# A change to a kernel

A Trainium2 kernel in raw Bass. Each change is traced through the code before it is run; then its result is given, and at the end why.

## The inputs

The reference program's inputs, by name, type and shape:

~~~text
x: float32 [6250, 96]
src: int32 [200000]
dst: int32 [200000]
edge_attr_96: float32 [200000, 96]
L0_gnn_W_edge: float32 [96, 96]
L0_gnn_b_edge: float32 [96]
L0_gnn_eps: float32 []
L0_gnn_W1: float32 [96, 96]
L0_gnn_b1: float32 [96]
L0_gnn_W2: float32 [96, 96]
L0_gnn_b2: float32 [96]
L1_gnn_W: float32 [96, 96]
L1_gnn_b: float32 [96]
~~~

## The kernel

This version passes the check below. Parts that the changes do not touch are left out, as marked.

~~~python
from contextlib import ExitStack
import math
import numpy as np
import concourse.bass as bass
from concourse import mybir
F32 = mybir.dt.float32
F16 = mybir.dt.float16
I16 = mybir.dt.int16
I32 = mybir.dt.int32
ALU = mybir.AluOpType
ACT = mybir.ActivationFunctionType
AX = mybir.AxisListType
P = 128
N = 6250
E = 200000
D = 96
NP = 125
NJ = N // NP
LN_EPS = 1e-5
MSG_EPS = 1e-7
T = 8
CE = T * P
T_END = -(-E // P) % T
NS = 4
RS = 8
IS = 16
NC = -(-E // (CE * NS)) * NS
HC = NC // 2
WIN = 128
WIN_LOG2 = 7
WN = 8
WC = WN * NJ
NB = -(-N // P)
BW = P // WN
BU = 6
FEAT = 5760
NE = 4
HIGH_ON_ACT = (2, 4)
NW2 = 2
NWIN = NB * BW
NPAD = NB * P - 1
NW = NPAD + 1 + WIN
MAXWIN = NW // WIN + 1
NT = NC * T
QT = -(-NT // P)
SC = 12
NSTEP = NC * SC
assert NSTEP > NT + NWIN - 1
GS = 3
GC = SC // GS
CB = 4
PW = 2
NPAIR = NWIN // PW
PB = CB // PW
OB = 4
SB = 392
assert NPAIR == SB and NPAIR % OB == 0
MW = 20
assert MW >= SC + GC + 2
MS = 5
LO_SCALE = 2048.0
P_SCALE = 0.25
COUNT_MAX = 2048.0
JG = 5
NG = NJ // JG
UC = 250
UP = UC // NJ
HB = 4
TH = T // 2
NU = 5
UN = NJ // NU
AU = 7
EVEN = NP // 16 * 16
def gnn_kernel(nc, x, src, dst, tile_src, tile_dst, edge_t, w_edge_t, b_edge, eps,
               w1_t, b1, w2_t, b2, wg, bg, out):
    table0 = nc.dram_tensor("table0", (N, D), F32, kind="Internal").ap()
    table1 = nc.dram_tensor("table1", (N, 2 * D), F32, kind="Internal").ap()
    residual = nc.dram_tensor("residual", (N, D), F32, kind="Internal").ap()
    counts = nc.dram_tensor("counts", (P, NWIN, WC), F16, kind="Internal").ap()
    with ExitStack() as ctx:
        def sb(name, shape, dt=F32):
            return ctx.enter_context(nc.sbuf_tensor(name, shape, dt))
        def sem(name):
            return ctx.enter_context(nc.semaphore(name))
        xs = sb("xs", [NP, NJ, D])
        features_buf = sb("features_buf", [P, NJ * D])
        hs = features_buf[0:NP, :].rearrange("p (j d) -> p j d", d=D)
        planes = sb("planes", [P, 2 * NW])
        acc = planes[0:D, :].rearrange("f (a n) -> f a n", a=2)
        zone = sb("zone", [P, NS * CE + SC * WC // 2])
        rows_buf = sb("rows_buf", [P, BW * WC])
        onehot = sb("onehot", [P, 2, T, WIN])
        onehot_x = sb("onehot_x", [P, T, WIN])
        index = sb("index", [P, IS, T], I32)
        dstf = sb("dstf", [P, NC * T])
        first_bc = sb("first_bc", [P, NC])
        rel_x = sb("rel_x", [P, T])
        win_step = sb("win_step", [P, MAXWIN])
        iota_w = sb("iota_w", [P, WIN])
        iota_c = sb("iota_c", [P, WC], I16)
        ident = sb("ident", [P, P])
        upper = sb("upper", [P, P])
        ones = sb("ones", [P, P])
        ones16 = sb("ones16", [P, P], F16)
        zeros = sb("zeros", [P, WC])
        iota_i = sb("iota_i", [P, P], I32)
        iota_d = sb("iota_d", [P, P], I32)
        iota_ti = sb("iota_ti", [P, QT], I32)
        iota_t = sb("iota_t", [P, QT])
        step_i = sb("step_i", [P, MAXWIN], I32)
        span = sb("span", [P, 2, NC])
        ends = sb("ends", [HC, 2, 2])
        dspan = sb("dspan", [HC, 2])
        ispan = sb("ispan", [HC, 2], I32)
        more_i = sb("more_i", [HC, 2], I32)
        more = sb("more", [HC, 2])
        diag = sb("diag", [HC, 2, HC])
        meta = sb("meta", [1, NC, MW], I32)
        tail = sb("tail", [1, NC + 1, 3], I32)
        ready = sb("ready", [1, NPAIR], I32)
        tstat = sb("tstat", [P, 3, QT])
        tstat_i = sb("tstat_i", [P, 3, QT], I32)
        tile_win = sb("tile_win", [P, 3, QT])
        disorder = sb("disorder", [P, QT])
        bad = sb("bad", [P, 4])
        good = sb("good", [P, 3])
        reach = sb("reach", [P, QT])
        last_win = sb("last_win", [P, QT])
        row_sum = sb("row_sum", [P, NPAIR])
        fast = sb("fast", [1, 1], I32)
        exp_bias = sb("exp_bias", [P, 1])
        wet = sb("wet", [P, D])
        w1s = sb("w1s", [D, D])
        w2s = sb("w2s", [D, D])
        bias2 = sb("bias2", [NP, D])
        wgs = sb("wgs", [D + 1, D])
        b1c = sb("b1c", [D, 1])
# ... lines 138 to 147 left out
        soft = sb("soft", [P, 2, 4, 2 * D])
        rows = rows_buf[:, 0:RS * T * D].rearrange("p (s t d) -> p s t d", s=RS, t=T)
        rows_x = rows_buf[:, 0:NS * T * 2 * D].rearrange("p (s t d) -> p s t d", s=NS, t=T)
        edges = zone[:, 0:NS * CE].rearrange("p (s e) -> p s e", s=NS)
        pair_hot = zone[:, NS * CE:].bitcast(F16).rearrange("p (s c) -> p s c", s=SC)
# ... lines 153 to 167 left out
        after = flat_hot[:, NSTEP // 2 + SB:NSTEP // 2 + SB + P]
# ... lines 169 to 173 left out
        exps, products = scratch[:, 0:NE], scratch[:, NE:NE + NW2]
        units = [slice(u * UN, (u + 1) * UN) for u in range(NU)]
        HJ = NJ // 2
        stage = rows_buf[0:NP, 0:HJ * 2 * D].rearrange("p (j d) -> p j d", d=2 * D)
        uT = rows_buf[0:D, 0:N]
        h1t = zone[0:D + 1, 0:NB * P]
        own = zone[:, FEAT:FEAT + BU * D].rearrange("p (u d) -> p u d", u=BU)
        table16 = planes[:, 0:NJ * 2 * D].bitcast(F16).rearrange("p (j d) -> p j d", j=NJ)
        blocks = [buf.bitcast(F16) for buf in (planes[:, NJ * 2 * D:NJ * 2 * D + BW * WC // 2],
                                               rows_buf[:, 0:BW * WC // 2], rows_buf[:, BW * WC // 2:])]
        ps = ctx.enter_context(nc.psum_tensor("ps", [P, 8, 512], F32))
        ea_ps = ps[:, 0:2, 0:TH * D]
        sum_ps = [ps[0:D, 2 + k, 0:2 * WIN] for k in range(2)]
        count_ps = ps[:, 4:4 + CB, :].rearrange("p b c -> p (b c)")
        iota_ps = [ps[:, 2 + k, 2 * WIN:3 * WIN] for k in range(2)]
        x_in = [sem(f"x_in{u}") for u in range(NU)]
        filled = sem("filled")
        w_in = sem("w_in")
        dst_in = sem("dst_in")
        tile_dst_in = sem("tile_dst_in")
        tile_src_in = sem("tile_src_in")
        iota_ready = sem("iota_ready")
        const_ready = sem("const_ready")
        eps_ready = sem("eps_ready")
        variance = sem("variance")
        deviation = sem("deviation")
        scaled = sem("scaled")
        features = sem("features")
        more_features = sem("more_features")
        bias_row = sem("bias_row")
        bias_added = sem("bias_added")
        table_out = sem("table_out")
        span_ready = sem("span_ready")
        span_turned = sem("span_turned")
        windows_ready = sem("windows_ready")
        meta_ps = sem("meta_ps")
        meta_ready = sem("meta_ready")
        bad_ready = sem("bad_ready")
        bad_ps = sem("bad_ps")
        most_ready = sem("most_ready")
        before_ps = sem("before_ps")
        tail_out = sem("tail_out")
        part_ready = sem("part_ready")
        part_cast = sem("part_cast")
        row_out = sem("row_out")
        mask_ready = sem("mask_ready")
        mask_used = sem("mask_used")
        tile_ps = sem("tile_ps")
        part_ps = sem("part_ps")
        ready_ps = sem("ready_ps")
        part_out = sem("part_out")
        epsp_ready = sem("epsp_ready")
        turned = sem("turned")
        turned_out = sem("turned_out")
        hidden_ps = sem("hidden_ps")
        hidden_out = sem("hidden_out")
        node_ps = sem("node_ps")
        node_out = sem("node_out")
        fast_ready = sem("fast_ready")
        update_ready = sem("update_ready")
        out_done = sem("out_done")
        vchain = sem("vchain")
        gathers_begun = sem("gathers_begun")
        iota_moved = sem("iota_moved")
        index_in = [sem(f"index_in{h}") for h in range(2)]
        edges_in = [sem(f"edges_in{h}") for h in range(2)]
        rows_in = [sem(f"rows_in{u}") for u in range(RS)]
        x_index = [sem(f"x_index{h}") for h in range(2)]
        x_rows = [sem(f"x_rows{u}") for u in range(NS)]
        ea_done = sem("ea_done")
        add_done = sem("add_done")
        msg_done = sem("msg_done")
        onehot_done = sem("onehot_done")
        sum_done = sem("sum_done")
        acc_done = sem("acc_done")
        layer_summed = sem("layer_summed")
        x_first = [sem(f"x_first{l}") for l in range(2)]
        x_onehot = [sem(f"x_onehot{l}") for l in range(2)]
        x_sum = [sem(f"x_sum{l}") for l in range(2)]
        x_acc = [sem(f"x_acc{l}") for l in range(2)]
        row_done = sem("row_done")
        pair_done = sem("pair_done")
        step_done = sem("step_done")
        moved = sem("moved")
        cleared = sem("cleared")
        first_clear = sem("first_clear")
        stored = [sem(f"stored{u}") for u in range(OB)]
        logit_ready = sem("logit_ready")
        exp_ready = sem("exp_ready")
        stage_ready = sem("stage_ready")
        stage_out = sem("stage_out")
        fexp_ready = sem("fexp_ready")
        exp_high = [sem(f"exp_high{k}") for k in range(2)]
        exp_low = sem("exp_low")
        weighted_ready = sem("weighted_ready")
        weighted_high = sem("weighted_high")
        parts_ready = sem("parts_ready")
        general_step = sem("general_step")
        block_in = [sem(f"block_in{u}") for u in range(3)]
        block_ps = sem("block_ps")
        soft_done = sem("soft_done")
        soft_turned = sem("soft_turned")
        soft_step = [sem(f"soft_step{k}") for k in range(6)]
        soft_added = sem("soft_added")
        ones_ready = sem("ones_ready")
        residual_out = sem("residual_out")
        own_out = sem("own_out")
        residual_in = [sem(f"residual_in{u}") for u in range(BU)]
        final_ps = sem("final_ps")
        final_ready = sem("final_ready")
        final_out = [sem(f"final_out{u}") for u in range(BU)]
        def load(engine, row, lo, n, most):
            regs = [engine.alloc_register(engine_name(engine) + f"_reg{k}") for k in range(n)]
            engine.reg_load(regs, row[0:1, bass.ds(lo, n)])
            values = [engine.snap(r, min_val=0, max_val=m) for r, m in zip(regs, most)]
            for r in regs:
                engine.free_register(r)
            return values
        def at_least_zero(engine, value, most):
            reg = engine.alloc_register(engine_name(engine) + "_low")
            engine.reg_alu(reg, value, 0, ALU.max)
            bounded = engine.snap(reg, min_val=0, max_val=most)
            engine.free_register(reg)
            return bounded
        names = [0]
        def engine_name(engine):
            names[0] += 1
            return f"meta{names[0]}"
        flat_meta = meta[:, :, :].rearrange("a c m -> a (c m)")
        flat_tail = tail[:, :, :].rearrange("a c m -> a (c m)")
        def by_column(buf):
            return buf.rearrange("f (p j) -> f j p", j=NJ)
        def turned_group(dest, g):
            return [(by_column(dest)[:, g * JG + j0:g * JG + j0 + n, :],
                     ps[0:D, 2 * (g % 2) + b, 0:n * P].rearrange("f (j p) -> f j p", p=P)[:, :, 0:NP])
                    for b, j0, n in ((0, 0, 4), (1, 4, 1))]
        def fast_of(engine):
            engine.wait_ge(fast_ready, 1)
            return engine.value_load(fast[0:1, 0:1], min_val=0, max_val=1)
        def tile_groups(b):
            return range(max(0, b * SB - NWIN) // P, min(QT, (b * SB + SB - 1) // P + 1))
        def by_tile(buf, dt):
            return buf.bitcast(dt).rearrange("p (q e) -> p q e", q=QT)
        own_rows = table0
        def wait_high(engine, u):
            on_act = u in HIGH_ON_ACT
            engine.wait_ge(exp_high[on_act], sum((v in HIGH_ON_ACT) == on_act for v in range(u + 1)))
        t1 = table1.rearrange("(p j) d -> p j d", j=NJ)
        block = ctx.enter_context(nc.Block())
        @block.sync
        def _(sp):
            def load_index(c, half):
                u = half * (IS // 2)
                sp.dma_start(index[:, u:u + IS // 2, :].rearrange("p s t -> p (s t)"),
                             src[:, bass.ds(c * T, T * IS // 2)]).then_inc(index_in[half], 16)
            def load_edges(c, half):
                u = half * (NS // 2)
                sp.dma_start(edges[0:D, u:u + NS // 2, :].rearrange("f s e -> f (s e)"),
                             edge_t[:, bass.ds(c * CE, CE * NS // 2)]).then_inc(edges_in[half], 16)
            nodes = x.rearrange("(p j) d -> p j d", j=NJ)
            for u in range(NU):
# ... lines 335 to 350 left out
            def edges_after(c, half):
                sp.wait_ge(ea_done, c + 2)
                load_edges(c + NS, half)
            def index_after(c, half):
                sp.wait_ge(add_done, c + 2 * RS)
                load_index(c + IS, half)
            with sp.Fori(0, NC // IS - 1) as i:
                for u in range(0, IS, 2):
                    edges_after(i * IS + u, u // 2 % 2)
                    if u % RS == RS - 2:
                        index_after(i * IS + (u + 2 - RS), u // RS)
            for c in range(NC - IS - NS, NC - NS, 2):
                edges_after(c, c // 2 % 2)
                if c == NC - NS - IS + RS - 2:
                    index_after(c + 2 - RS, 0)
            with sp.If(fast_of(sp) > 0):
                def block_load(b):
                    sp.dma_start(blocks[b % 3], counts[:, b * BW:(b + 1) * BW, :].rearrange("p w c -> p (w c)")
                                 ).then_inc(block_in[b % 3], 16)
                def own_store(u):
                    sp.wait_ge(features, NU + u + 1)
                    for part in (slice(0, EVEN), slice(EVEN, NP)):
                        sp.dma_start(own_rows.rearrange("(p j) d -> p j d", j=NJ)[part, units[u], :],
                                     hs[part, units[u], :]).then_inc(own_out, 16)
                block_load(0)
                sp.wait_ge(node_out, NG)
                block_load(1)
                for part in (slice(0, EVEN), slice(EVEN, NP)):
                    sp.dma_start(residual.rearrange("(p j) d -> p j d", j=NJ)[part], xs[part, :, :]
                                 ).then_inc(residual_out, 16)
                for u in range(NU - 2):
                    own_store(u)
                for u in range(NU - 2, NU):
                    own_store(u)
                block_load(2)
                sp.wait_ge(own_out, 2 * NU * 16)
                sp.wait_ge(step_done, SC + NSTEP)
                for b in range(2):
                    sp.dma_start(own[:, b, :], own_rows[b * P:(b + 1) * P, :]).then_inc(residual_in[b], 16)
                for b in range(3, NB):
                    sp.wait_ge(block_ps, b)
                    block_load(b)
            with sp.Else():
                for half in range(2):
                    sp.wait_ge(stage_ready, half + 1)
                    sp.dma_start(t1[:, half * HJ:(half + 1) * HJ, :], stage).then_inc(stage_out, 16)
                sp.wait_ge(node_out, 2 * NG)
                sp.dma_start(out.rearrange("(p j) d -> p j d", j=NJ), xs[:, :, :]).then_inc(out_done, 16)
                sp.wait_ge(out_done, 16)
            sp.end_ifs()
        @block.gpsimd
        def _(pool):
            nc.gpsimd.iota(iota_d[:, :], pattern=[[1, P]], base=0, channel_multiplier=-1).then_inc(iota_ready, 1)
            nc.gpsimd.iota(iota_i[:, :], pattern=[[1, P]], base=0, channel_multiplier=0).then_inc(iota_ready, 1)
            nc.gpsimd.iota(iota_ti[:, :], pattern=[[P, QT]], base=0, channel_multiplier=1).then_inc(iota_ready, 1)
            nc.gpsimd.iota(step_i[:, :], pattern=[[WIN, MAXWIN]], base=WIN,
                           channel_multiplier=0).then_inc(iota_ready, 1)
            nc.gpsimd.memset(ones[:, :], 1.0).then_inc(filled, 1)
            nc.gpsimd.memset(ones16[:, :], 1.0).then_inc(filled, 1)
            nc.gpsimd.iota(iota_s, pattern=[[1, NSTEP]], base=0, channel_multiplier=0,
                           allow_small_or_imprecise_dtypes=True).then_inc(iota_ready, 1)
            nc.gpsimd.iota(iota_c[:, :], pattern=[[1, WC]], base=0, channel_multiplier=0,
                           allow_small_or_imprecise_dtypes=True).then_inc(iota_ready, 1)
            nc.gpsimd.memset(zeros[:, :], 0.0).then_inc(filled, 1)
            pool.wait_ge(filled, 3)
            pool.wait_ge(iota_ready, 6)
            nc.gpsimd.memset(node_t[D:P, :, :], 1.0).then_inc(filled, 1)
            pool.wait_ge(scaled, NU)
            nc.gpsimd.memset(zone[D:P, 0:NS * CE], 1.0).then_inc(filled, 1)
            def gather(into, table, at, signal, tiles=T):
                for t in range(tiles):
                    nc.gpsimd.indirect_dma_start(
                        out=into[:, t, :], out_offset=None, in_=table,
                        in_offset=bass.IndirectOffsetOnAxis(ap=at[:, t:t + 1], axis=0)).then_inc(signal, 16)
            def chunk_rows(i, u, paced=True, tiles=T):
                c = i * IS + u
                if paced:
                    pool.wait_ge(ea_done, c - (RS - 2))
                if u % RS == 0:
                    pool.wait_ge(index_in[u % IS // RS], (i + (u // IS + 1)) * 16)
                pool.sem_inc(gathers_begun, 1)
                gather(rows[:, u % RS], table0, index[:, u % IS], rows_in[u % RS], tiles)
            pool.wait_ge(table_out, 2 * NU * 16)
            for u in range(RS):
                chunk_rows(0, u, False)
            with pool.Fori(0, (NC - RS) // IS) as i:
                for u in range(RS, RS + IS):
                    chunk_rows(i, u)
            for u in range(RS + (NC - RS) // IS * IS, NC - 1):
                chunk_rows(0, u)
            chunk_rows(0, NC - 1, tiles=T_END)
            with pool.If(fast_of(pool) < 1):
                pool.wait_ge(step_done, SC + NSTEP)
                nc.gpsimd.memset(zone[D:P, NS * CE:NB * P], 1.0).then_inc(ones_ready, 1)
                pool.wait_ge(stage_out, 32)
                with pool.Fori(0, NC // NS) as i:
                    for u in range(NS):
                        pool.wait_ge(sum_done, i * NS + (u + NC + 2))
                        pool.wait_ge(x_index[u // 2], (i + 1) * 16)
                        pool.sem_inc(gathers_begun, 1)
                        gather(rows_x[:, u], table1, index[:, u], x_rows[u])
            pool.end_ifs()
        @block.tensor
        def _(pe):
            pe.sem_inc(sum_done, NS)
            pe.sem_inc(step_done, SC)
            pe.sem_inc(mask_used, MS)
            pe.sem_inc(block_ps, 2)
            def transposes(layer):
                for g in range(NG):
                    pe.wait_ge(features, layer * NU + g * JG // UN + 1)
                    if layer == 0 and (g + 1) * JG % UN == 0:
                        pe.wait_ge(more_features, g * JG // UN + 1)
                    if g >= 2:
                        pe.wait_ge(turned_out, layer * NG + g - 1)
                    for k in range(JG):
                        last = nc.tensor.transpose(
                            ps[0:D, 2 * (g % 2) + k // 4, (k % 4) * P:(k % 4) * P + NP],
                            hs[:, g * JG + k, :], ident[0:NP, 0:NP])
                    last.then_inc(turned, 1)
            def sums(layer, u, into, hot, tiles=range(T)):
                values = (msg[:, u % 2], rows_x[:, u])[layer]
                for part in range(layer + 1):
                    for t in tiles:
                        last = nc.tensor.matmul(into[:, part * WIN:(part + 1) * WIN],
                                                values[:, t, part * D:(part + 1) * D],
                                                hot[:, t, :], start=(t == 0), stop=(t == T - 1))
                return last
            def more_sums(layer, u, more_of, before_of):
                with pe.If(more_of > 0):
                    with pe.Fori(0, more_of) as k:
                        pe.wait_ge(x_onehot[layer], before_of + k + 1)
                        sums(layer, u, sum_ps[u % 2], onehot_x[:, :, :]).then_inc(x_sum[layer], 1)
            def edge_linear(u, half):
                for t in range(half * TH, (half + 1) * TH):
                    last = nc.tensor.matmul(ea_ps[:, half, (t % TH) * D:(t % TH + 1) * D],
                                            edges[:, u, t * P:(t + 1) * P], wet[:, :], start=True, stop=True)
                return last
            def count_checks(g):
                if g == 0:
                    pe.wait_ge(bad_ready, 2)
                    nc.tensor.transpose(ps[0:1, 6, 0:P], bad[:, 2:3], ident[:, :]).then_inc(bad_ps, 1)
            def node_layer(ready, n_ready, inputs, weight, layer):
                pe.wait_ge(ready, n_ready)
                for g in range(NG):
                    if g >= 4:
                        pe.wait_ge(node_out, layer * NG + g - 3)
                    for k in range(JG):
                        last = nc.tensor.matmul(ps[0:NP, g % 4, k * D:(k + 1) * D],
                                                inputs[:, g * JG + k, :], weight[:, :],
                                                start=True, stop=True)
                    last.then_inc(node_ps, 1)
                    if layer == 0:
                        count_checks(g)
            pe.wait_ge(const_ready, 1)
            pe.wait_ge(filled, 4)
            pe.wait_ge(span_ready, 1)
            for q in range(2):
                for half in range(2):
                    last = nc.tensor.transpose(ps[0:HC, 6, (2 * q + half) * P:(2 * q + half + 1) * P],
                                               span[:, q, half * HC:(half + 1) * HC], ident[:, :])
            last.then_inc(span_turned, 1)
            transposes(0)
            pe.wait_ge(windows_ready, 1)
            for half in range(2):
                nc.tensor.matmul(ps[0:1, 7, half * HC:(half + 1) * HC], ends[:, 0, half:half + 1],
                                 ident[0:HC, 0:HC], start=True, stop=True)
                nc.tensor.matmul(ps[0:1, 7, NC + half * HC:NC + (half + 1) * HC], more[:, half:half + 1],
# ... lines 519 to 579 left out
            def count_steps(c, u, g, banks, free):
                pe.wait_ge(pair_done, c * GC + (g + 1))
                pe.wait_ge(cleared, free)
                for k in range(GS):
                    nc.tensor.matmul(count_ps[:, bass.ds(banks[k], WC)], row_hot[:, u % 2, g * GS + k, :],
                                     pair_hot[:, g * GS + k, :], start=False, stop=False,
                                     skip_group_check=True).then_inc(step_done, 1)
            def steps_of(c):
                values = load(pe, flat_meta, c * MW, SC + GC + 2,
                              [(CB - 1) * 512] * SC + [NPAIR] * GC + [MAXWIN, NC * MAXWIN])
                free = [at_least_zero(pe, values[SC + g], NPAIR) for g in range(GC)]
                more_of, before_of = values[SC + GC:]
                return ([(values[g * GS:(g + 1) * GS], free[g]) for g in range(GC)],
                        [more_of, at_least_zero(pe, before_of, NC * MAXWIN)])
            def chunk(i, u, ends=False):
# ... lines 595 to 599 left out
                pe.wait_ge(msg_done, c + 1)
                pe.wait_ge(edges_in[v // 2], (i + (1 if v else 2)) * 16)
                edge_linear(v, 0)
                count_steps(c, u, 1, *steps[1])
# ... lines 604 to 615 left out
            def last_sums(c, u):
                pe.wait_ge(msg_done, c + 1)
                pe.wait_ge(onehot_done, c + 1)
                pe.wait_ge(acc_done, c + 1)
                for t in range(T_END):
                    last = nc.tensor.matmul(sum_ps[u % 2][:, 0:WIN], msg[:, u % 2, t, :], onehot[:, u % 2, t, :],
                                            start=(t == 0), stop=(t == T_END - 1))
                last.then_inc(sum_done, 1)
                more_of, before_of = load(pe, flat_tail, (c + 1) * 3, 2, [MAXWIN, NC * MAXWIN])
                more_sums(0, u, more_of, at_least_zero(pe, before_of, NC * MAXWIN))
# ... lines 626 to 643 left out
                def block_sums(s, b):
                    pe.wait_ge(block_in[b % 3], (b // 3 + 1) * 16)
                    pe.wait_ge(soft_done, s + 1)
                    for j in range(NJ):
                        last = nc.tensor.matmul(
                            ps[:, s % 2, 0:4 * D], blocks[b % 3][0:NP].rearrange("p (d j) -> p j d", j=NJ)[:, j, :],
                            table16[0:NP, j, :], start=(j == 0), stop=(j == NJ - 1))
                    last.then_inc(block_ps, 1)
                def turn(b, u):
                    pe.wait_ge(soft_done, b + 3)
                    pe.wait_ge(soft_added, b + 1)
                    nc.tensor.transpose(ps[0:D, 2 + u % 2, 0:P], soft[:, u % 2, 3, 0:D], ident[:, :]
                                        ).then_inc(soft_turned, 1)
                def finish(b, u):
                    pe.wait_ge(soft_added, b + 3)
                    pe.wait_ge(final_ready, b + 1)
                    nc.tensor.matmul(ps[:, 4 + u % 2, 0:D], node_t[0:D + 1, u % 2, :], wgs[:, :],
                                     start=True, stop=True).then_inc(final_ps, 1)
# ... lines 662 to 683 left out
            with pe.Else():
                pe.wait_ge(node_out, NG)
                transposes(1)
                with pe.Fori(0, NC // NS) as i:
                    for u in range(NS):
                        c = i * NS + u
                        more_of, before_of = load(pe, flat_tail, c * 3 + 3, 2, [MAXWIN, NC * MAXWIN])
                        before_of = at_least_zero(pe, before_of, NC * MAXWIN)
                        pe.wait_ge(x_rows[u], (i + 1) * (16 * T))
                        pe.wait_ge(onehot_done, c + (1 + NC))
                        pe.wait_ge(acc_done, c + (1 + NC))
# ... lines 695 to 700 left out
        def _(act):
# ... lines 702 to 704 left out
            def deviation_of(layer, u):
                act.wait_ge(variance, layer * NU + u + 1)
                nc.scalar.activation(deviations[:, units[u]], mean_var[:, units[u], 1], ACT.Sqrt,
                                     bias=ln_eps[0:NP, 0:1]).then_inc(deviation, 1)
            def feature(layer, u):
                act.wait_ge(scaled, layer * NU + u + 1)
                for j in range(u * UN, u * UN + (AU, UN)[layer]):
                    last = nc.scalar.activation(hs[:, j, :], xs[:, j, :], ACT.Relu, scale=inverse[:, j:j + 1],
                                                bias=shift[:, j:j + 1])
                last.then_inc(features, 1)
            def norm(layer, store):
                deviation_of(layer, 0)
                for u in range(1, NU):
                    deviation_of(layer, u)
                    feature(layer, u - 1)
                    store(u - 1)
                feature(layer, NU - 1)
                store(NU - 1)
            def table_store(u):
                act.wait_ge(features, u + 1)
                act.wait_ge(more_features, u + 1)
                for part in (slice(0, EVEN), slice(EVEN, NP)):
                    act.dma_start(table0.rearrange("(p j) d -> p j d", j=NJ)[part, units[u], :],
                                  hs[part, units[u], :]).then_inc(table_out, 16)
            def load_index(c, half):
                u = half * (NS // 2)
                act.dma_start(index[:, u:u + NS // 2, :].rearrange("p s t -> p (s t)"),
                              src[:, bass.ds(c * T, T * NS // 2)]).then_inc(x_index[half], 16)
            act.wait_ge(eps_ready, 1)
            nc.scalar.activation(ln_eps[:, 1:2], ln_eps[:, 0:1], ACT.Sqrt)
# ... lines 735 to 738 left out
            for g in range(NG):
                act.wait_ge(turned, g + 1)
                for into, group in turned_group(acc[:, 0, 0:N], g):
                    last = nc.scalar.activation(into, group, ACT.Copy, scale=epsp[:, 0:1])
                last.then_inc(turned_out, 1)
            act.wait_ge(meta_ps, 1)
# ... lines 745 to 757 left out
            def close(p, k, needed):
                bank = count_ps.rearrange("p (b c) -> p b c", b=CB)[:, PW * (k % PB):PW * (k % PB + 1), 0:WC]
                act.wait_ge(step_done, at_least_zero(act, needed, SC + NSTEP))
                act.wait_ge(stored[k], p * (16 // OB) + (16 - k * (16 // OB)))
                nc.scalar.activation(count_out[:, k], bank, ACT.Copy,
                                     accum_out=row_sum[:, bass.ds(p, 1)]).then_inc(moved, 1)
                act.wait_ge(moved, p + 1)
                nc.scalar.activation(bank, zeros[:, :].rearrange("p (w c) -> p w c", w=1).to_broadcast([P, PW, WC]),
                                     ACT.Copy).then_inc(cleared, 1)
                act.dma_start(counts[:, bass.ds(p * PW, PW), :], count_out[:, k]).then_inc(stored[k], 16)
            act.wait_ge(table_out, 2 * NU * 16)
            act.wait_ge(filled, 5)
# ... lines 770 to 785 left out
                def exp_of(u):
                    act.wait_ge(features, NU + u + 1)
                    if u >= NE:
                        act.wait_ge(weighted_ready, u - NE + 1)
                        wait_high(act, u - NE)
                        act.wait_ge(exp_low, u - NE + 1)
                    nc.scalar.activation(exps[:, u % NE], hs[:, units[u], :], ACT.Exp, bias=exp_bias[0:NP, 0:1]
                                         ).then_inc(fexp_ready, 1)
                def exp_high_of(u):
                    act.wait_ge(fexp_ready, u + 1)
                    nc.scalar.activation(table16[0:NP, units[u], 2 * D:3 * D], exps[:, u % NE], ACT.Copy,
                                         scale=1.0 / LO_SCALE).then_inc(exp_high[1], 1)
                def product_high(u):
                    act.wait_ge(weighted_ready, u + 1)
                    nc.scalar.activation(table16[0:NP, units[u], 0:D], products[:, u % NW2], ACT.Copy,
                                         scale=1.0 / LO_SCALE).then_inc(weighted_high, 1)
# ... lines 802 to 816 left out
                def rows_of(s):
                    n = min(P, N - s * P)
                    return n, slice(s * P, s * P + n)
                def residual_load(s):
                    n, rows_at = rows_of(s)
                    if s >= 2:
                        act.dma_start(own[0:n, s % BU, :], own_rows[rows_at, :]).then_inc(residual_in[s % BU], 16)
                    act.dma_start(final[0:n, s % BU, :], residual[rows_at, :]).then_inc(residual_in[s % BU], 16)
# ... lines 825 to 854 left out
        def _(dve):
            def chained(signal):
                steps = [0]
                def chain(ins):
                    steps[0] += 1
                    ins.then_inc(signal, 1)
                    dve.wait_ge(signal, steps[0])
                return chain
            chain = chained(vchain)
            def moments_of(layer, u):
                for j in range(u * UN, (u + 1) * UN):
                    last = nc.vector.bn_stats(out=moments[:, j, :], in_=xs[:, j, :])
                chain(last)
                for j in range(u * UN, (u + 1) * UN):
                    last = nc.vector.bn_aggr(out=mean_var[:, j, :], in_=moments[:, j, :])
                last.then_inc(variance, 1)
            def scale_of(layer, u):
                dve.wait_ge(deviation, layer * NU + u + 1)
                chain(nc.vector.reciprocal(inverse[:, units[u]], deviations[:, units[u]]))
                nc.vector.scalar_tensor_tensor(shift[:, units[u]], mean_var[:, units[u], 0], -1.0,
                                               inverse[:, units[u]], ALU.mult, ALU.mult).then_inc(scaled, 1)
            def features_of(u):
                dve.wait_ge(scaled, u + 1)
                for j in range(u * UN + AU, (u + 1) * UN):
                    last = nc.vector.tensor_scalar(hs[:, j, :], xs[:, j, :], inverse[:, j:j + 1], shift[:, j:j + 1],
                                                   ALU.mult, ALU.add)
                chain(last)
                rest = hs[:, u * UN + AU:(u + 1) * UN, :]
                nc.vector.tensor_scalar(rest, rest, 0.0, None, ALU.max).then_inc(more_features, 1)
            def hot(into, n, columns, numbers=iota_w[:, :]):
                return nc.vector.tensor_tensor(
                    into, numbers.rearrange("p (a j) -> p a j", a=1).to_broadcast([P, n, P]),
                    columns.rearrange("p (k a) -> p k a", a=1).to_broadcast([P, n, P]), ALU.is_equal)
            def add_window(layer, sums_of, first):
                window = acc[:, 0:layer + 1, bass.ds(first, WIN)]
                return nc.vector.tensor_tensor(
                    window, window, sums_of[:, 0:(layer + 1) * WIN].rearrange("f (a w) -> f a w", w=WIN), ALU.add)
            def take_sums(layer, u, c, values):
# ... lines 893 to 897 left out
                with dve.If(n > 0):
                    with dve.Fori(0, n) as k:
                        nc.vector.tensor_scalar(rel_x[:, :], dstf[:, bass.ds(c * T, T)],
                                                win_step[:, bass.ds(k, 1)], None,
                                                ALU.subtract).then_inc(x_first[layer], 1)
                        dve.wait_ge(x_first[layer], before + k + 1)
                        dve.wait_ge(acc_done, c + (3 + layer * NC))
                        hot(onehot_x[:, :, :], T, rel_x[:, :]).then_inc(x_onehot[layer], 1)
                        dve.wait_ge(x_sum[layer], before + k + 1)
                        at = nc.s_assert_within(
                            first + (k + 1) * WIN, 0, NPAD,
                            skip_runtime_bounds_check_because="it is at most the chunk's last node")
                        add_window(layer, sum_ps[u % 2], at).then_inc(x_acc[layer], 1)
                        dve.wait_ge(x_acc[layer], before + k + 1)
            def add_node(layer, g):
                dve.wait_ge(node_ps, layer * NG + g + 1)
                part = xs[:, g * JG:(g + 1) * JG, :].rearrange("p j d -> p (j d)")
                nc.vector.tensor_tensor(part, part, ps[0:NP, g % 4, 0:JG * D], ALU.add).then_inc(node_out, 1)
            dve.sem_inc(acc_done, 2)
            dve.sem_inc(add_done, RS)
            dve.sem_inc(part_out, 2)
            dve.sem_inc(soft_done, 2)
# ... lines 920 to 989 left out
            dve.wait_ge(bad_ps, 1)
            chain(nc.vector.tensor_scalar(good[:, 0:1], ps[:, 6, 0:1], 0.0, None, ALU.is_equal))
            chain(nc.vector.scalar_tensor_tensor(reach[:, :], tile_win[:, 1, :], good[:, 0:1], iota_t[:, :],
                                                 ALU.mult, ALU.add))
            chain(nc.vector.tensor_scalar(last_win[:, :], tile_win[:, 1, :], good[:, 0:1], None, ALU.mult))
            dve.wait_ge(iota_ready, 6)
            done = 0
            for b in range(NSTEP // SB):
                for q in tile_groups(b):
                    done += 1
                    dve.wait_ge(mask_used, done)
                    nc.vector.tensor_scalar(masks[:, (done - 1) % MS, :], iota_s[:, b * SB:(b + 1) * SB],
                                            reach[:, q:q + 1], None, ALU.is_gt).then_inc(mask_ready, 1)
            for q in range(QT):
                done += 1
                dve.wait_ge(mask_used, done)
                nc.vector.tensor_scalar(masks[:, (done - 1) % MS, :], odd_s, last_win[:, q:q + 1], None,
                                        ALU.is_ge).then_inc(mask_ready, 1)
            dve.wait_ge(part_cast, 3)
            for b in range(NSTEP // SB):
                dve.wait_ge(tile_ps, b + 1)
                last = nc.vector.tensor_scalar(step_tile[:, b * SB:(b + 1) * SB], ps[:, b, 0:SB],
                                               float(tile_groups(b)[0] * P), float(NT - 1), ALU.add, ALU.min)
            chain(last)
            dve.wait_ge(ready_ps, 1)
            chain(nc.vector.scalar_tensor_tensor(ready[:, :], ps[0:1, 6, 0:NPAIR], float(NT - 1), odd_s[0:1, :],
                                                 ALU.min, ALU.add))
            chain(nc.vector.tensor_scalar(ready[:, :], ready[:, :], SC + 1, None, ALU.add))
            def tile_masks(b, done):
                for q in tile_groups(b):
                    done += 1
                    dve.wait_ge(mask_used, done)
                    nc.vector.tensor_scalar(masks[:, (done - 1) % MS, :], step_tile[:, b * SB:(b + 1) * SB],
                                            iota_t[:, q:q + 1], None, ALU.is_equal).then_inc(mask_ready, 1)
                return done
            done = tile_masks(0, done)
            for b in range(NSTEP // SB):
                if b + 1 < NSTEP // SB:
                    done = tile_masks(b + 1, done)
                these = slice(b * SB, (b + 1) * SB)
                chain(nc.vector.tensor_tensor(neg_win, step_tile[:, these], iota_s[:, these], ALU.subtract))
                dve.wait_ge(part_ps, b + 1)
                bank = 3 * (b % 2)
                chain(nc.vector.scalar_tensor_tensor(step_pair[:, these], neg_win, float(WC), ps[:, bank + 1, 0:SB],
                                                     ALU.mult, ALU.add))
                nc.vector.scalar_tensor_tensor(step_pair[:, these], ps[:, bank, 0:SB], 512.0, step_pair[:, these],
                                               ALU.mult, ALU.add).then_inc(part_out, 1)
            step_win = step_tile[0:1, :].bitcast(I32)
            chain(nc.vector.tensor_tensor(step_win, iota_s[0:1, :], step_tile[0:1, :], ALU.subtract))
            pair_no = meta[:, :, SC:SC + GC]
            chain(nc.vector.tensor_scalar(pair_no, step_win.rearrange("a (c g s) -> a c g s", g=GC, s=GS)[:, :, :, GS - 1],
                                          PW.bit_length() - 1, None, ALU.logical_shift_right))
            nc.vector.tensor_scalar(pair_no, pair_no, 1, None, ALU.add)
            nc.vector.tensor_scalar(meta[:, :, 0:SC], step_win.rearrange("a (c s) -> a c s", s=SC), CB - 1, 9,
                                    ALU.bitwise_and, ALU.logical_shift_left).then_inc(meta_ready, 1)
            dve.wait_ge(turned_out, NG)
            dve.wait_ge(row_out, NSTEP // SB)
            for k in range(2):
                nc.vector.tensor_copy(iota_ps[k], iota_w[:, :]).then_inc(iota_moved, 1)
            dve.wait_ge(iota_moved, 2)
            dve.wait_ge(meta_ready, 1)
            dve.wait_ge(tail_out, 5)
            by_bank = ea_ps.rearrange("p a (b d) -> p a b d", d=D)
            def add_rows(i, u):
                dve.wait_ge(ea_done, i * IS + (u + 1))
                into = rows[:, u % RS].rearrange("p (a b) d -> p a b d", b=TH)
                rounds = i * (IS // RS) + (1 + u // RS)
                dve.wait_ge(rows_in[u % RS], rounds * (16 * T))
                nc.vector.tensor_tensor(by_bank, by_bank, into, ALU.add).then_inc(add_done, 1)
            def last_rows(c):
                ea = by_bank[:, 0, 0:T_END, :]
                dve.wait_ge(ea_done, c + 1)
                dve.wait_ge(rows_in[c % RS], (c // RS) * (16 * T) + 16 * T_END)
                nc.vector.tensor_tensor(ea, ea, rows[:, c % RS, 0:T_END, :], ALU.add).then_inc(add_done, 1)
                dve.wait_ge(add_done, c + RS + 1)
                nc.vector.tensor_scalar(msg[:, c % 2, 0:T_END, :], ea, 0.0, None, ALU.max).then_inc(msg_done, 1)
            def take_max(i, u):
                dve.wait_ge(add_done, i * IS + (u + RS + 1))
                dve.wait_ge(sum_done, i * IS + (u + 3))
                nc.vector.tensor_scalar(msg[:, u % 2].rearrange("p (a b) d -> p a b d", b=TH), by_bank,
                                        0.0, None, ALU.max).then_inc(msg_done, 1)
            def edge_hots(i, u):
                dve.wait_ge(sum_done, i * IS + (u + 3))
                hot(onehot[:, u % 2], T, dstf[:, bass.ds(i * (IS * T) + u * T, T)], iota_ps[u % 2]
                    ).then_inc(onehot_done, 1)
            def row_hots(i, u):
                hot(row_hot[:, u % 2], SC, step_row[:, bass.ds(i * (IS * SC) + u * SC, SC)], iota_ps[u % 2]
                    ).then_inc(row_done, 1)
            def pair_hots(i, u, g):
                dve.wait_ge(step_done, i * (IS * SC) + (u * SC + (g + 1) * GS))
                for k in range(g * GS, (g + 1) * GS):
                    last = nc.vector.tensor_scalar(pair_hot[:, k, :], iota_c[:, :],
                                                   step_pair[:, bass.ds(i * (IS * SC) + (u * SC + k), 1)], None,
                                                   ALU.is_equal)
                last.then_inc(pair_done, 1)
            limits = [MAXWIN, NC * MAXWIN, NPAD]
            def period(i, u, last_values):
                pair_hots(i, u, 0)
                edge_hots(i, u + 1)
                pair_hots(i, u, 1)
                dve.wait_ge(step_done, i * (IS * SC) + (u + 1) * SC)
                row_hots(i, u + 1)
                pair_hots(i, u, 2)
                if last_values:
                    take_sums(0, u - 1, i * IS + (u - 1), last_values)
                pair_hots(i, u, 3)
            def next_rows(i, u):
                add_rows(i, u + 1)
                take_max(i, u + 1)
            def half_turn(i, u0, skip, ends=False):
                values = load(dve, flat_tail, i * (3 * IS) + u0 * 3 + 3 * skip, 3 * (NS - skip), limits * (NS - skip))
                values = [None] * skip + [values[3 * k:3 * k + 3] for k in range(NS - skip)]
                for u in range(NS - 1):
                    period(i, u0 + u, values[u])
                    if not ends or u + 2 < NS:
                        next_rows(i, u0 + u)
                u = NS - 1
                if not ends:
                    period(i, u0 + u, values[u])
                    next_rows(i, u0 + u)
                else:
                    last_rows(NC - 1)
                    for g in range(GC - 1):
                        pair_hots(i, u0 + u, g)
                    take_sums(0, u0 + u - 1, i * IS + (u0 + u - 1), values[u])
            edge_hots(0, 0)
            row_hots(0, 0)
            add_rows(0, 0)
            take_max(0, 0)
            half_turn(0, 0, 1)
            with dve.Fori(0, NC // IS - 1) as i:
                for u0 in range(NS, IS + NS, NS):
                    half_turn(i, u0, 0)
            for u0 in range(NS, IS + NS, NS):
                half_turn(NC // IS - 1, u0, 0, u0 == IS)
                if u0 == NS:
                    dve.wait_ge(w_in, 16 * 9)
                    dve.wait_ge(features, NU)
                    for u in range(NU):
                        nc.vector.tensor_tensor(
# ... lines 1130 to 1160 left out
                def weigh(u):
                    dve.wait_ge(fexp_ready, u + 1)
                    if u >= NW2:
                        dve.wait_ge(weighted_high, u - NW2 + 1)
                        dve.wait_ge(parts_ready, u - NW2 + 1)
                    nc.vector.scalar_tensor_tensor(products[:, u % NW2], hs[:, units[u], :], P_SCALE, exps[:, u % NE],
                                                   ALU.mult, ALU.mult).then_inc(weighted_ready, 1)
                def exp_high_of(u):
                    dve.wait_ge(fexp_ready, u + 1)
                    nc.vector.tensor_scalar(table16[0:NP, units[u], 2 * D:3 * D], exps[:, u % NE], 1.0 / LO_SCALE, None,
                                            ALU.mult).then_inc(exp_high[0], 1)
                def exp_rest(u):
                    wait_high(dve, u)
                    nc.vector.scalar_tensor_tensor(table16[0:NP, units[u], 3 * D:4 * D],
                                                   table16[0:NP, units[u], 2 * D:3 * D], -LO_SCALE, exps[:, u % NE],
                                                   ALU.mult, ALU.add).then_inc(exp_low, 1)
                def product_rest(u):
                    dve.wait_ge(weighted_ready, u + 1)
                    dve.wait_ge(weighted_high, u + 1)
                    nc.vector.scalar_tensor_tensor(table16[0:NP, units[u], D:2 * D], table16[0:NP, units[u], 0:D],
                                                   -LO_SCALE, products[:, u % NW2],
                                                   ALU.mult, ALU.add).then_inc(parts_ready, 1)
# ... lines 1183 to 1228 left out
                def add_aggregate(b, slot):
                    dve.wait_ge(soft_turned, b + 1)
                    nc.vector.tensor_copy(node_t[0:D, slot, :], ps[0:D, 2 + slot, 0:P]).then_inc(soft_added, 1)
                def add_final(b, u, i, n=P):
                    dve.wait_ge(final_ps, b + 1)
                    to = final[0:n, u % BU, :]
                    nc.vector.tensor_tensor(to, to, ps[0:n, 4 + u % 2, 0:D], ALU.add).then_inc(final_ready, 1)
# ... lines 1236 to 1245 left out
            with dve.Else():
                chain = chained(general_step)
                for g in range(NG):
                    dve.wait_ge(turned, NG + g + 1)
                    for into, group in turned_group(h1t[0:D, 0:N], g):
                        last = nc.vector.tensor_copy(into, group)
                    last.then_inc(turned_out, 1)
                for half in range(2):
# ... lines 1254 to 1261 left out
                with dve.Fori(0, NC // NS) as i:
                    for u in range(NS):
                        c = i * NS + u
                        values = load(dve, flat_tail, c * 3 + 3, 3, limits)
                        dve.wait_ge(sum_done, c + (3 + NC))
                        hot(onehot[:, u % 2], T, dstf[:, bass.ds(c * T, T)]).then_inc(onehot_done, 1)
                        if u:
                            take_sums(1, u - 1, c - 1, last_values)
# ... lines 1270 to 1281 left out
_ORDER = ("x", "src", "dst", "tile_src", "tile_dst", "edge_t", "w_edge_t", "b_edge", "eps",
          "w1_t", "b1", "w2_t", "b2", "wg", "bg")
def kernel(x, src, dst, edge_attr_96, L0_gnn_W_edge, L0_gnn_b_edge, L0_gnn_eps, L0_gnn_W1, L0_gnn_b1,
           L0_gnn_W2, L0_gnn_b2, L1_gnn_W, L1_gnn_b):
    import concourse.bacc as bacc
    from concourse.bass_utils import run_bass_kernel_spmd
    def tiles(a, n, pad):
        full = np.full((n * P,), pad, np.int32)
        full[:E] = np.asarray(a)
        return full.reshape(n, P)
    def by_tile(t):
        return np.ascontiguousarray(t.reshape(QT, P, P).transpose(1, 0, 2).reshape(P, QT * P))
    chunks = NC + NS
    edge_t = np.zeros((D, chunks * CE), np.float32)
    edge_t[:, :E] = np.asarray(edge_attr_96).T
    dst_tiles = tiles(dst, QT * P, NPAD)
    arrays = {
        "x": np.asarray(x),
        "src": np.ascontiguousarray(tiles(src, chunks * T, 0).T),
        "dst": np.ascontiguousarray(tiles(dst, NC * T, NPAD).T),
        "tile_src": by_tile(tiles(src, QT * P, 0)),
        "tile_dst": by_tile(dst_tiles),
        "edge_t": edge_t,
# ... lines 1305 to 1315 left out
    args = [nc.dram_tensor(k, arrays[k].shape, mybir.dt.from_np(arrays[k].dtype), kind="ExternalInput").ap()
            for k in _ORDER]
    out = nc.dram_tensor("out", (N, D), F32, kind="ExternalOutput").ap()
# ... lines 1319 to 1322 left out
~~~

## The check

Each version is built for the chip and then run in the instruction-level simulator with its race detector on. The run must end, and the outputs must be finite and agree with the reference within bounds. A version can fail by a data race, a semaphore race, a deadlock, NaN or inf, wrong values, a read of memory that it has not written, or a refusal by the build. The simulator fills memory that was never written with NaN and refuses most reads of bytes that still belong to an earlier tile. The race detector takes semaphore waits and drains, with what follows from them, as order. Queue order serves between TensorE's matmuls and transposes, except in the row-tile case below; on another engine it does not order a compute instruction's write after an earlier compute instruction's read, whatever the distance. It also counts as data races, when nothing orders them, two engines on one PSUM bank and 32-partition quadrant, reads included; two matmuls from different row tiles of one tiling mode into one bank and quadrant; and two Pool instructions in which different Q7 cores both read or both write the same 16 partitions, the cores being counted from each operand's start partition. A wait on an engine's compute instruction covers its earlier compute instructions. Most reads of SBUF or PSUM bytes last written under another tensor's name are refused, padding included.

## Change 1, to the kernel above

~~~diff
--- before.py
+++ after.py
@@ -67,6 +67,7 @@
 UP = UC // NJ
 HB = 4
 TH = T // 2
+TL = T - 1
 NU = 5
 UN = NJ // NU
 AU = 7
@@ -238,6 +239,7 @@
         index_in = [sem(f"index_in{h}") for h in range(2)]
         edges_in = [sem(f"edges_in{h}") for h in range(2)]
         rows_in = [sem(f"rows_in{u}") for u in range(RS)]
+        last_in = [sem(f"last_in{u}") for u in range(RS)]
         x_index = [sem(f"x_index{h}") for h in range(2)]
         x_rows = [sem(f"x_rows{u}") for u in range(NS)]
         ea_done = sem("ea_done")
@@ -417,19 +419,21 @@
             nc.gpsimd.memset(node_t[D:P, :, :], 1.0).then_inc(filled, 1)
             pool.wait_ge(scaled, NU)
             nc.gpsimd.memset(zone[D:P, 0:NS * CE], 1.0).then_inc(filled, 1)
-            def gather(into, table, at, signal, tiles=T):
+            def gather(into, table, at, signal, last, tiles=T):
                 for t in range(tiles):
                     nc.gpsimd.indirect_dma_start(
                         out=into[:, t, :], out_offset=None, in_=table,
-                        in_offset=bass.IndirectOffsetOnAxis(ap=at[:, t:t + 1], axis=0)).then_inc(signal, 16)
+                        in_offset=bass.IndirectOffsetOnAxis(ap=at[:, t:t + 1], axis=0)).then_inc(signal if t < TL else last, 16)
             def chunk_rows(i, u, paced=True, tiles=T):
                 c = i * IS + u
+                if u:
+                    pool.wait_ge(rows_in[(u - 1) % RS], i * (2 * 16 * TL) + ((u - 1) // RS + 1) * (16 * TL))
                 if paced:
                     pool.wait_ge(ea_done, c - (RS - 2))
                 if u % RS == 0:
                     pool.wait_ge(index_in[u % IS // RS], (i + (u // IS + 1)) * 16)
                 pool.sem_inc(gathers_begun, 1)
-                gather(rows[:, u % RS], table0, index[:, u % IS], rows_in[u % RS], tiles)
+                gather(rows[:, u % RS], table0, index[:, u % IS], rows_in[u % RS], last_in[u % RS], tiles)
             pool.wait_ge(table_out, 2 * NU * 16)
             for u in range(RS):
                 chunk_rows(0, u, False)
@@ -448,7 +452,7 @@
                         pool.wait_ge(sum_done, i * NS + (u + NC + 2))
                         pool.wait_ge(x_index[u // 2], (i + 1) * 16)
                         pool.sem_inc(gathers_begun, 1)
-                        gather(rows_x[:, u], table1, index[:, u], x_rows[u])
+                        gather(rows_x[:, u], table1, index[:, u], x_rows[u], x_rows[u])
             pool.end_ifs()
         @block.tensor
         def _(pe):
@@ -1054,12 +1058,13 @@
                 dve.wait_ge(ea_done, i * IS + (u + 1))
                 into = rows[:, u % RS].rearrange("p (a b) d -> p a b d", b=TH)
                 rounds = i * (IS // RS) + (1 + u // RS)
-                dve.wait_ge(rows_in[u % RS], rounds * (16 * T))
+                dve.wait_ge(rows_in[u % RS], rounds * (16 * TL))
+                dve.wait_ge(last_in[u % RS], rounds * 16)
                 nc.vector.tensor_tensor(by_bank, by_bank, into, ALU.add).then_inc(add_done, 1)
             def last_rows(c):
                 ea = by_bank[:, 0, 0:T_END, :]
                 dve.wait_ge(ea_done, c + 1)
-                dve.wait_ge(rows_in[c % RS], (c // RS) * (16 * T) + 16 * T_END)
+                dve.wait_ge(rows_in[c % RS], (c // RS) * (16 * TL) + 16 * T_END)
                 nc.vector.tensor_tensor(ea, ea, rows[:, c % RS, 0:T_END, :], ALU.add).then_inc(add_done, 1)
                 dve.wait_ge(add_done, c + RS + 1)
                 nc.vector.tensor_scalar(msg[:, c % 2, 0:T_END, :], ea, 0.0, None, ALU.max).then_inc(msg_done, 1)
~~~

### Trace

1. Hunks in diff order.
- `TL = T - 1`, so 7.
- Eight new semaphores, `last_in[0..7]`.
- `gather` takes an extra argument `last`. Tiles t < 7 signal `signal`, and tile 7 signals `last`.
- `chunk_rows` gains a Pool wait on `rows_in[(u - 1) % RS]` when u is nonzero, and passes `last_in[u % RS]`.
- The general-path gather passes `x_rows[u]` for both signals.
- `add_rows` waits on `rows_in` at rounds*112 and on `last_in` at rounds*16.
- `last_rows` waits on `rows_in` at (c // 8)*112 + 48.

No buffer, bank, shape or index changes.

2. Constants. 200000 edges make 1563 tiles, and 1563 % 8 = 3, so `T_END` = 3. `NC` = 49*4 = 196, `RS` = 8, `IS` = 16. A full chunk now adds 7*16 = 112 to its slot of `rows_in` and 16 to `last_in`. The last chunk, 195, uses tiles 0 to 2, all below `TL`; it adds 48 to `rows_in[3]` and nothing to `last_in[3]`.

3. Are there enough semaphores? The printed list is whole. It comes to 5 for `x_in` and 48 singles through `iota_moved`, then 18 through `x_rows`: 71. The chunk-loop group, with its four pairs, brings 86, then 92 at `first_clear` and 96 with `stored`. The tail runs through `parts_ready` and `general_step` (108), `block_in` (111), `soft_step` (120), `residual_in` (130) and `final_out` (138). Eight more give 146. The Trainium skill's overview counts 256 per NeuronCore, of which some are reserved; 146 likely fits.

4. Are the call signatures consistent? `gather(into, table, at, signal, last, tiles=T)` is called in `chunk_rows` with six positional arguments in that order. The general path gives five, leaving `tiles` at 8. With both signals equal to `x_rows[u]`, a chunk still adds 128 there, which is what the PE line `pe.wait_ge(x_rows[u], (i + 1) * (16 * T))` expects. All signals are still +16 per DMA.

5. The new Pool wait, first trips. Chunk 0 skips it. Chunk 1 waits for `rows_in[0]` >= 0 + (0 + 1)*112 = 112, exactly what chunk 0's first seven gathers give. Chunk 7 waits for `rows_in[6]` >= 112, from chunk 6. None of these targets depends on a later Pool instruction.

6. In the Fori, with i from 0 to 10 and u from 8 to 23:
- i=0, u=8: slot 7, 0 + (7 // 8 + 1)*112 = 112. Chunk 7 is that slot's first use.
- i=0, u=23: slot 6, (22 // 8 + 1) = 3, so 336. Chunks 6, 14 and 22 give three uses.
- i=1, u=8: c=24, slot 7, 224 + 112 = 336. Chunks 7, 15 and 23 give three.
- i=10, u=23: c=183, slot 6, 2240 + 336 = 2576 = 23*112. Chunk 182 is use 22 + 1 = 23.

The factor of 2 per trip is `IS // RS`, so the loop target always equals the number issued.

7. The tail has u from 184 to 194 and i=0. At u=184 the slot is 7 and the target (22 + 1)*112 = 2576; chunk 183 is use 23. For chunk 195 the slot is 2 and the target is (194 // 8 + 1) = 25 times 112, or 2800; chunk 194 is use 25. The targets can be reached and are not exceeded.

8. Can different increments meet the Pool wait? When Pool waits on slot (c-1) % 8, the only later increments to that slot come from chunk c+7 onward, which Pool itself issues afterwards. The target equals the total issued, so all seven gathers must have completed. The DMA page warns that two DMAs sharing one semaphore make an intermediate value ambiguous; here only full totals are awaited. The eighth gather of c-1 may still be flying, but it signals another semaphore and writes tile 7 of its own slot.

9. DVE side of the same question: could increments from chunk c+8 satisfy the waits for chunk c? Pool issues chunk c+8 after `pool.wait_ge(ea_done, c + 8 - 6)`, which is c+2, so the edge product of chunk c+1 is done. PE reaches that product only past `pe.wait_ge(msg_done, c + 1)`, and DVE raises `msg_done` in `take_max` after `add_rows` of chunk c has passed both waits. Part of `chunk` is left out, but this wait and `edge_linear(v, 0)` are printed. The same chain keeps the new gathers from overwriting a slot before its add has read it.

10. Do the DVE counts match? `add_rows` uses rounds = 2i + 1 + u // 8.
- i=0, u=0: rows 112, last 16.
- i=5, u=12: chunk 92, slot 4, rounds 12; 92 // 8 + 1 = 12, so 1344 and 192.
- i=11, u=18: chunk 194, slot 2, rounds 25; 2800 and 400.

The two waits precede the one add over all eight tiles, so every byte read is covered, tile 7 included.

11. The last chunk: `last_rows(195)` waits for `rows_in[3]` >= 24*112 + 48 = 2736. Slot 3 was used by chunks 3, 11, ..., 187, which is 24 full uses, then 48 more. It reads only tiles 0 to 2. The tile-7 gather of chunk 187 was awaited by that chunk's add at `last_in[3]` = 384. No stray DMA remains in `rows_buf` when it is reused.

12. Is reloading `index` still ordered? `sp.wait_ge(add_done, c + 2 * RS)` with a seed of 8 means chunks through c+7 were added. Each such add waited on both semaphores, so the tile-7 gather's read of its index column is covered as well.

13. Can the new wait close a cycle? Pool waits only for DMAs it has already issued, whose `table_out` and index waits have passed. No engine has to act for them to finish. Later, `ea_done >= c-6` needs chunk c-7's edge product and so chunk c-8's add, whose gathers were all issued long before. `gathers_begun` still gets one increment per chunk. Any waiter on it is in left-out lines, but its increments come at most later, after DMAs that complete on their own.

14. Weighing. All counts match at the first, middle, tail and last trips, and no new data access is made. The riskiest access is DVE's read of tile 7 in a slot, now signalled apart from its siblings; `dve.wait_ge(last_in[u % RS], rounds * 16)` closes it. The remaining doubt lies in left-out lines that might use `rows_in`. The forecast is a pass.

Verdict before the run: it passes the check (chance of passing: 93 in 100).

### Result

The version passed the check. It also gave the right result on a Trainium2 chip.

## Why change 1 passed

A near version failed with a semaphore race:

~~~text
SemaphoreRace: Pool (I-369) waits for semaphore $157 rows_in0 >= 112, which can be met by Pool (I-346) (incremented it to 16), Pool (I-349) (incremented it to 32), Pool (I-352) (incremented it to 48), Pool (I-355) (incremented it to 64), Pool (I-358) (incremented it to 80), Pool (I-361) (incremented it to 96), Pool (I-364) (incremented it to 112) and also by Pool (I-349) (incremented it to 32), Pool (I-352) (incremented it to 48), Pool (I-355) (incremented it to 64), Pool (I-358) (incremented it to 80), Pool (I-361) (incremented it to 96), Pool (I-364) (incremented it to 112), Pool (I-367) (incremented it to 128): on hardware the wait may pass after either.
~~~

From that version to this one (the hunks that bear on the fault; one other is left out):

~~~diff
--- before.py
+++ after.py
@@ -68,4 +68,5 @@
 HB = 4
 TH = T // 2
+TL = T - 1
 NU = 5
 UN = NJ // NU
@@ -239,4 +240,5 @@
         edges_in = [sem(f"edges_in{h}") for h in range(2)]
         rows_in = [sem(f"rows_in{u}") for u in range(RS)]
+        last_in = [sem(f"last_in{u}") for u in range(RS)]
         x_index = [sem(f"x_index{h}") for h in range(2)]
         x_rows = [sem(f"x_rows{u}") for u in range(NS)]
@@ -418,13 +420,13 @@
             pool.wait_ge(scaled, NU)
             nc.gpsimd.memset(zone[D:P, 0:NS * CE], 1.0).then_inc(filled, 1)
-            def gather(into, table, at, signal, tiles=T):
+            def gather(into, table, at, signal, last, tiles=T):
                 for t in range(tiles):
                     nc.gpsimd.indirect_dma_start(
                         out=into[:, t, :], out_offset=None, in_=table,
-                        in_offset=bass.IndirectOffsetOnAxis(ap=at[:, t:t + 1], axis=0)).then_inc(signal, 16)
+                        in_offset=bass.IndirectOffsetOnAxis(ap=at[:, t:t + 1], axis=0)).then_inc(signal if t < TL else last, 16)
             def chunk_rows(i, u, paced=True, tiles=T):
                 c = i * IS + u
                 if u:
-                    pool.wait_ge(rows_in[(u - 1) % RS], i * (2 * 16 * T) + ((u - 1) // RS * (16 * T) + 16 * (T - 1)))
+                    pool.wait_ge(rows_in[(u - 1) % RS], i * (2 * 16 * TL) + ((u - 1) // RS + 1) * (16 * TL))
                 if paced:
                     pool.wait_ge(ea_done, c - (RS - 2))
@@ -432,5 +434,5 @@
                     pool.wait_ge(index_in[u % IS // RS], (i + (u // IS + 1)) * 16)
                 pool.sem_inc(gathers_begun, 1)
-                gather(rows[:, u % RS], table0, index[:, u % IS], rows_in[u % RS], tiles)
+                gather(rows[:, u % RS], table0, index[:, u % IS], rows_in[u % RS], last_in[u % RS], tiles)
             pool.wait_ge(table_out, 2 * NU * 16)
             for u in range(RS):
@@ -1057,10 +1059,11 @@
                 into = rows[:, u % RS].rearrange("p (a b) d -> p a b d", b=TH)
                 rounds = i * (IS // RS) + (1 + u // RS)
-                dve.wait_ge(rows_in[u % RS], rounds * (16 * T))
+                dve.wait_ge(rows_in[u % RS], rounds * (16 * TL))
+                dve.wait_ge(last_in[u % RS], rounds * 16)
                 nc.vector.tensor_tensor(by_bank, by_bank, into, ALU.add).then_inc(add_done, 1)
             def last_rows(c):
                 ea = by_bank[:, 0, 0:T_END, :]
                 dve.wait_ge(ea_done, c + 1)
-                dve.wait_ge(rows_in[c % RS], (c // RS) * (16 * T) + 16 * T_END)
+                dve.wait_ge(rows_in[c % RS], (c // RS) * (16 * TL) + 16 * T_END)
                 nc.vector.tensor_tensor(ea, ea, rows[:, c % RS, 0:T_END, :], ALU.add).then_inc(add_done, 1)
                 dve.wait_ge(add_done, c + RS + 1)
~~~

The delicate place is the Pool wait at the head of `chunk_rows`. It is meant to hold chunk c back until seven of the eight gathers of chunk c-1 have landed.

In the near version all eight raised `rows_in`, 16 each, to 128, while the wait asked for 16 * (T - 1) = 112. The message lists the sets that meet it: the seven increments from I-346 to I-364, or a run that leaves out I-346 and includes I-367. A value of 112 therefore did not say which gathers had finished.

Now `.then_inc(signal if t < TL else last, 16)` sends the eighth gather to `last_in`. `rows_in[0]` can reach only 7 * 16 = 112 from chunk 0, and the slot's next increments come from chunk 8, which Pool issues later. 112 is the full total, met in one way only. The targets keep pace: `(u - 1) // RS + 1` rounds of 112, plus 224 per loop trip.

The DVE add still covers tile 7, because `dve.wait_ge(last_in[u % RS], rounds * 16)` stands beside the `rows_in` wait.

The deciding rule comes from the message, and the Trainium skill's DMA page agrees: an intermediate value of a semaphore shared by DMAs in flight does not tell which data has landed.

The trace in hindsight. The forecast was right. Step 8 decided it: every increment issued to the slot is needed for the target, and the eighth gather signals elsewhere. That is exactly what the near version lacked. The recounted numbers hold: 2576 at u=23 of trip 10 and at u=184, 2800 for chunk 195, 2736 in `last_rows`, and 138 + 8 = 146 semaphores. Step 9 leaned partly on `chunk`, some of which is left out. Steps 13 and 14 left open who uses `gathers_begun` and whether unseen lines use `rows_in`; the pass shows that neither breaks the check, and the chip run gave the right result.

To carry over. When a wait is added for only some of the DMAs that share a semaphore, check that every increment of that semaphore which its target does not count is ordered after the wait or after the increments that it counts. If the remaining DMAs are moved to a second semaphore, check that every consumer of their data is ordered after them as well, as the add here is by its waits on both, with the counts redone.
